# A change to a kernel

A Trainium2 kernel in Tile. Each change is traced through the code before it is run; then its result is given, and at the end why.

## The inputs

From the reference program:

~~~python
kernel_name = 'mk_hybrid_d1_jaxref_r8_52dbc0'
~~~

The reference program's inputs, by name, type and shape:

~~~text
L0_attn_a_x: float32 [4, 1024, 128]
L0_attn_a_Wq: float32 [128, 128]
L0_attn_a_Wk: float32 [128, 128]
L0_attn_a_Wv: float32 [128, 128]
L0_attn_a_Wo: float32 [128, 128]
L0_attn_b_ln_g: float32 [128]
L0_attn_b_ln_b: float32 [128]
L0_attn_b_W_in: float32 [128, 512]
L0_attn_b_conv_w: float32 [256, 4]
L0_attn_b_conv_b: float32 [256]
L0_attn_b_W_xp: float32 [256, 40]
L0_attn_b_W_dt: float32 [8, 256]
L0_attn_b_b_dt: float32 [256]
L0_attn_b_A_log: float32 [256, 16]
L0_attn_b_D_param: float32 [256]
L0_attn_b_W_out: float32 [256, 128]
L0_attn_b_res_scale: float32 [1]
L0_ffn_k0: bool [256, 512]
L0_ffn_k1: bool [512, 512]
L0_ffn_k2: bool [512, 128]
L0_ffn_s0: float32 []
L0_ffn_s1: float32 []
L0_ffn_s2: float32 []
~~~

## The kernel

This version passes the check below. Parts that the changes do not touch are left out, as marked.

~~~python
from contextlib import ExitStack, contextmanager
from itertools import chain
import concourse.bass as bass
import concourse.tile as tile
from concourse import bass_utils, mybir
from concourse._compat import with_exitstack
F32 = mybir.dt.float32
BF16 = mybir.dt.bfloat16
I32 = mybir.dt.int32
U8 = mybir.dt.uint8
F32R = mybir.dt.float32r
AF = mybir.ActivationFunctionType
ALU = mybir.AluOpType
AX = mybir.AxisListType
PSUM = bass.MemoryType.PSUM
P = 128
B, T, C = 4, 1024, 128
NP = B // 2
R = 64
NT = T // R
H, HD = 16, 8
W = 32
SCALE = HD**-0.5
NEG = -1.0e30
EPS = 1e-5
FF = 512
E, N, DC, DR = 256, 16, 4, 8
NH = E // P
CH = 512
@with_exitstack
def hybrid_kernel(ctx: ExitStack, tc: tile.TileContext, x, Wq, Wk, Wv, Wo, ln_g, ln_b, W_in, conv_w,
# ... lines 32 to 34 left out
    class InOrder:
        def __init__(self, engine):
            self.engine = engine
        def __getattr__(self, name):
            def issue(*args, **kwargs):
                ins = getattr(self.engine, name)(*args, **kwargs)
                return tc.keep_in_program_order(ins) if keep else ins
            return issue
    ve, te, sc, gp = (InOrder(e) for e in (nc.vector, nc.tensor, nc.scalar, nc.gpsimd))
    const = ctx.enter_context(tc.tile_pool(name="const", bufs=1))
    xpool = ctx.enter_context(tc.tile_pool(name="xpool", bufs=1))
    small = ctx.enter_context(tc.tile_pool(name="small", bufs=4))
    dram = ctx.enter_context(tc.tile_pool(name="dram", bufs=1, space=bass.MemoryType.DRAM))
    pools = []
    def bank(name):
        return pools[-1].tile([P, CH], F32, tag="ps", name=name)
    @contextmanager
    def banks(n):
        with tc.tile_pool(name=f"psum{len(pools)}", bufs=n, space=PSUM) as pool:
            pools.append(pool)
            yield
            pools.pop()
    xs = []
    for bp in range(NP):
        t = xpool.tile([P, NT, C], F32, tag=f"x{bp}", name=f"x{bp}")
        xs.append(t)
    def load_x(bp, cs, second):
        for c in cs:
            for b2 in range(2):
                (second if b2 else nc.sync).dma_start(
                    xs[bp][b2 * R : (b2 + 1) * R, 4 * c : 4 * c + 4, :],
                    x[2 * bp + b2].rearrange("(m r) c -> r m c", r=R)[:, 4 * c : 4 * c + 4, :],
                )
    ident = const.tile([P, P], F32, name="ident")
    prev_mask = const.tile([P, W], I32, name="prev_mask")
    own_t = const.tile([P, W], F32, name="own_t")
    prev_t = const.tile([P, W], F32, name="prev_t")
    HB = H // 2
    head_of = const.tile([P, HB], F32, name="head_of")
    k0s = const.tile([P, 2, FF], U8, name="k0s")
    k1s = const.tile([P, 4, FF], U8, name="k1s")
    k2s = const.tile([P, 4, C], U8, name="k2s")
    scal = const.tile([P, 4], F32, name="scal")
    def load_mlp():
        for t, k in ((k0s, k0), (k1s, k1), (k2s, k2)):
            nc.sync.dma_start(t, k.rearrange("(i p) f -> p i f", p=P))
        for i, s in enumerate((s0, s1, s2, res_scale)):
            nc.sync.dma_start(scal[:, i : i + 1], s.partition_broadcast(P))
    def tables(stats, scales):
        with tc.tile_pool(name="setup", bufs=1) as setup:
            row = setup.tile([P, P], I32, name="row")
            gp.iota(row, pattern=[[0, P]], base=0, channel_multiplier=1)
            col = setup.tile([P, P], I32, name="col")
# ... lines 88 to 92 left out
            eight = setup.tile([P, HB], I32, name="eight")
# ... lines 94 to 103 left out
    spread_ids = const.tile([P, 2, N], I32, name="spread_ids")
    neg = const.tile([P, 1], F32, name="neg")
    nc.gpsimd.memset(neg, NEG)
    warm = const.tile([P, 1], F32, name="warm")
    minus_half = const.tile([P, 8], F32, name="minus_half")
    nc.gpsimd.memset(minus_half, -0.5)
    one_t = const.tile([P, 1], F32, name="one_t")
    nc.gpsimd.memset(one_t, 1.0)
    among_scans = [False]
    def ln_sums(src, name, soon=False):
        n = src.shape[1]
        st = small.tile([P, n, 6], F32, tag="st", name=f"st_{name}")
        mv = small.tile([P, n, 2], F32, tag="mv", name=f"mv_{name}")
# ... lines 117 to 137 left out
    def ln_stats(src, name, soon):
        n = src.shape[1]
        mv = yield from ln_sums(src, name, soon)
        yield Piece(gp=1.7)
        rs = small.tile([P, 2, n], F32, tag="rs", name=f"rs_{name}")
        gp.tensor_scalar_add(rs[:, 0], mv[:, :, 1], EPS)
        gp.tensor_tensor(rs[:, 0], rs[:, 0], minus_half[:, :n], ALU.pow)
        gp.tensor_scalar_mul(rs[:, 1], mv[:, :, 0], -1.0)
        gp.tensor_mul(rs[:, 1], rs[:, 1], rs[:, 0])
        yield Piece()
        return rs
    def ln_apply(dst, src, scale, bias):
        for i in range(src.shape[1]):
            sc.activation(
                dst[:, i, :], src[:, i, :], AF.Identity, bias=bias[:, i : i + 1], scale=scale[:, i : i + 1]
            )
    def attention(actx):
        wp = actx.enter_context(tc.tile_pool(name="attw", bufs=1))
        ap2 = actx.enter_context(tc.tile_pool(name="att2", bufs=2))
        ap3 = actx.enter_context(tc.tile_pool(name="att3", bufs=3))
        pw = actx.enter_context(tc.tile_pool(name="attps", bufs=1, space=PSUM))
        pr = actx.enter_context(tc.tile_pool(name="attpr", bufs=5, space=PSUM))
        tiles = [(bp, m) for bp in range(NP) for m in range(NT)]
        def spare(name):
            return pr.tile([P, CH], F32, tag="pr", name=name)
        kxs = [wp.tile([P, 4, HB, P], F32, name=f"kx{i}") for i in range(2)]
        VQ = W + 4
        vbs = [wp.tile([P, 16, 4, VQ], F32, name=f"vb{i}") for i in range(2)]
        wqkv = wp.tile([P, 3, C], F32, name="wqkv")
        woT = wp.tile([P, C], F32, name="woT")
        wsrc = ap3.tile([P, 4, C], F32, name="wsrc", tag="prod")
# ... lines 169 to 174 left out
        def weights_in():
            wt = spare("wt")
            for i in range(4):
                te.transpose(wt[:, i * C : (i + 1) * C], wsrc[:, i], ident)
            sc.copy(wqkv.rearrange("p i c -> p (i c)"), wt[:, : 3 * C])
            sc.copy(woT, wt[:, 3 * C :])
        norms, sums = {}, {}
        def stats(cc, tiles_of=range(4)):
            bp, c = divmod(cc, NT // 4)
            if cc not in sums:
                sums[cc] = small.tile([P, 4, 2], F32, tag="mva", name=f"mva{cc}", bufs=2)
            mv = sums[cc]
            for i in tiles_of:
                st = small.tile([P, 6], F32, tag="sta", name=f"sta{cc}_{i}", bufs=2)
                ve.bn_stats(st, xs[bp][:, 4 * c + i, :])
                ve.bn_aggr(mv[:, i, :], st)
        def scales(cc):
            mv = sums.pop(cc)
            rs = norms[cc] = small.tile([P, 2, 4], F32, tag="rsa", name=f"rsa{cc}", bufs=2)
            gp.tensor_scalar_add(rs[:, 0], mv[:, :, 1], EPS)
            gp.tensor_tensor(rs[:, 0], rs[:, 0], minus_half[:, :4], ALU.pow)
            gp.tensor_scalar_mul(rs[:, 1], mv[:, :, 0], -1.0)
            gp.tensor_mul(rs[:, 1], rs[:, 1], rs[:, 0])
# ... lines 198 to 203 left out
        kv = [ap2.tile([P, NT, 2 * C], F32, name=f"kv{bp}", tag="kv") for bp in range(NP)]
        vS = [ap2.tile([P, C, NT], F32, name=f"vS{bp}", tag="vS") for bp in range(NP)]
        prep = {}
        def prep_steps(cc):
            bp, c = divmod(cc, NT // 4)
            yield
            xn = ap2.tile([P, 4, C], F32, name=f"xn{cc}", tag="xn")
# ... lines 211 to 221 left out
            xnT = ap2.tile([P, CH], F32, name=f"xnT{cc}", tag="xnT")
# ... lines 223 to 227 left out
            def project(i):
                pn = spare(f"pn{cc}_{i}")
                te.matmul(
                    pn[:, : 3 * C], xnT[:, i * P : (i + 1) * P], wqkv.rearrange("p i c -> p (i c)"),
                    start=True, stop=True,
                )
                return pn
            qs = ap2.tile([P, 4, C], F32, name=f"qs{cc}", tag="qs")
            def keep_rows(i, pn):
                m = 4 * c + i
                sc.copy(qs[:, i], pn[:, :C])
                sc.copy(kv[bp][:, m], pn[:, C : 3 * C])
                sc.copy(vS[bp][:, :, m], pn[:, 2 * C : 3 * C])
            yield
            kx = kxs[cc % 2]
            qT = ap2.tile([P, CH], F32, name=f"qT{cc}", tag="qT")
# ... lines 244 to 250 left out
            else:
                kT = ap2.tile([P, CH], F32, name=f"kT{cc}", tag="kT")
# ... lines 253 to 267 left out
            vd = dram.tile([4, P, C], F32, name=f"vd{cc}")
            nc.sync.dma_start(vd.rearrange("t p c -> p t c"), kv[bp][:, 4 * c : 4 * c + 4, C:])
            vr = ap2.tile([P, 16, C], F32, name=f"vr{cc}", tag="vr")
# ... lines 271 to 276 left out
        def scores(i):
# ... lines 278 to 281 left out
            ps = psum["s", i] = pw.tile([P, H, 2, W], F32, name=f"ps{i}", tag="ps")
# ... lines 283 to 298 left out
            S[i] = ap2.tile([P, H, W + NT - 1], F32, name=f"S{i}", tag="S")
        def keep_scores(i):
            sc.copy(S[i][:, :, :W], psum["s", i][:, :, 0, :])
        def product(i):
            bp, m = tiles[i]
            if m:
                prods[i] = ap3.tile([P, NT - 1, C], F32, name=f"prod{i}", tag="prod")
                gp.tensor_tensor(
                    prods[i][:, :m], kv[bp][:, :m, :C],
                    prep[i // 4][2][:, i % 4 : i % 4 + 1, :].to_broadcast([P, m, C]), ALU.mult,
                )
# ... lines 310 to 323 left out
        def softmax_scores(i):
            bp, m = tiles[i]
            n = W + m
            s = S[i]
            if m:
                ve.tensor_reduce(
                    s[:, :, W:n].rearrange("p h m -> p m h"),
                    prods.pop(i)[:, :m].rearrange("p m (h d) -> p m h d", h=H), AX.X, ALU.add,
                )
            mx = pw.tile([P, H], F32, name=f"mx{i}", tag="mx")
            ve.tensor_reduce(mx, s[:, :, :n], AX.X, ALU.max)
            ve.tensor_tensor(s[:, :, :n], s[:, :, :n], mx.unsqueeze(2).to_broadcast([P, H, n]), ALU.subtract)
        def softmax_exp(i):
            m = tiles[i][1]
            e = ap3.tile([P, H * (W + NT - 1)], F32, name=f"E{i}", tag="E")
            E[i] = e[:, : H * W], e[:, H * W : H * (W + m)].rearrange("p (h m) -> p h m", h=H)
            s = S.pop(i)
            sc.activation(
                E[i][0].rearrange("p (h k) -> p h k", h=H), s[:, :, :W], AF.Exp, scale=SCALE
            )
            if m:
                sc.activation(E[i][1], s[:, :, W : W + m], AF.Exp, scale=SCALE)
        def strided_products(i):
            bp, m = tiles[i]
            if m:
                prodv[i] = ap3.tile([P, C, NT - 1], F32, name=f"prodv{i}", tag="prod")
                gp.tensor_tensor(
                    prodv[i][:, :, :m].rearrange("p (h d) m -> p h d m", h=H),
                    vS[bp][:, :, :m].rearrange("p (h d) m -> p h d m", h=H),
                    E[i][1].unsqueeze(2).to_broadcast([P, H, HD, m]), ALU.mult,
                )
        def strided(i):
            bp, m = tiles[i]
            sums_of = outs[i] = ap2.tile([P, 4, VQ], F32, name=f"or{i}", tag="or")
            if not m:
                gp.memset(sums_of, 0.0)
            else:
                ve.tensor_reduce(
                    sums_of[:, :, :W], prodv.pop(i)[:, :, :m].rearrange("p (j c) m -> p j c m", j=4), AX.X, ALU.add
                )
                ve.tensor_reduce(
                    sums_of[:, :, W:], E[i][1].rearrange("p (j a) m -> p j a m", j=4), AX.X, ALU.add
                )
        def weights(i):
            e = E[i][0]
            pt = psum["t", i] = spare(f"pt{i}")
            for j in range(4):
                te.transpose(pt[:, j * P : (j + 1) * P], e[:, j * P : (j + 1) * P], ident)
        def weights_own(i):
            eo = ap2.tile([P, 16, W], F32, name=f"eo{i}", tag="eo")
            pt3 = psum["t", i].rearrange("p (a q) -> p a q", q=W)
            ve.tensor_tensor(eo, pt3, own_t.unsqueeze(1).to_broadcast([P, 16, W]), ALU.mult)
            ep = ap2.tile([P, 16, W], F32, name=f"ep{i}", tag="ep")
            ew[i] = eo, ep
        def weights_all(i):
            sc.copy(ew[i][1].rearrange("p a q -> p (a q)"), psum.pop(("t", i)))
        def weights_before(i):
            eo, ep = ew[i]
            gp.tensor_sub(ep, ep, eo)
        def spread_values(cc, heads):
            vr = prep[cc][3]
            for a in heads:
                rows = slice(a * W, (a + 1) * W)
                src = vr[rows].rearrange("k g (j a d) -> k (g j) a d", j=4, d=HD)
                dst = vbs[cc % 2][rows].rearrange("k g j c -> k (g j) c")[:, :, :W]
                dst = dst.rearrange("k j (a d) -> k j a d", d=HD)
                sc.copy(dst[:, :, a], src[:, :, a])
        def values(i):
            bp, m = tiles[i]
            eo, ep = (t.rearrange("p (j g) q -> p j g q", g=4) for t in ew.pop(i))
            def value(g, j):
                k, g = divmod(4 * i + g, 16)
                return vbs[k % 2][:, g, j]
            pa = spare(f"pa{i}")[:, : 4 * VQ]
            psum["a", i] = pa.rearrange("p (j c) -> p j c", j=4)
            te.matmul(
                pa, ident, outs.pop(i).rearrange("p j c -> p (j c)"), start=True, stop=False, skip_group_check=True
            )
            for j in range(4):
# ... lines 403 to 414 left out
        def divide(i):
            pa = psum.pop(("a", i))
            rden = small.tile([P, 4, 4], F32, name=f"rden{i}", tag="rden", bufs=2)
            ve.reciprocal(rden, pa[:, :, W:])
            o = outs[i] = ap2.tile([P, C], F32, name=f"o{i}", tag="o")
            ve.tensor_tensor(
                o.rearrange("p (j a d) -> p j a d", j=4, a=4),
                pa[:, :, :W].rearrange("p j (a d) -> p j a d", a=4),
                rden.unsqueeze(3).to_broadcast([P, 4, 4, HD]), ALU.mult,
            )
        def turn_out(i):
            psum["o", i] = spare(f"po{i}")
            te.transpose(psum["o", i][:, :P], outs.pop(i), ident)
        def keep_out(i):
            outs[i] = ap2.tile([P, P], F32, name=f"oT{i}", tag="oT")
            sc.copy(outs[i], psum.pop(("o", i))[:, :P])
        def project_out(i):
            psum["y", i] = spare(f"py{i}")
            te.matmul(psum["y", i][:, :C], outs.pop(i), woT, start=True, stop=True)
        def residual(i):
            bp, m = tiles[i]
            ve.tensor_add(xs[bp][:, m, :], xs[bp][:, m, :], psum.pop(("y", i))[:, :C])
        LEAD = 7
        starts = {(3 if cc == 1 else 4 * cc) - LEAD: cc for cc in range(len(tiles) // 4)}
        preps = []
        last = len(tiles)
        for i in range(-LEAD, last + 5):
            def at(k, stage):
                if 0 <= i + k < last:
                    stage(i + k)
# ... lines 445 to 469 left out
            for p in preps:
                next(p, None)
            at(-4, turn_out)
            at(-3, values)
            at(-4, keep_out)
            for p in preps:
                next(p, None)
            cc, step = divmod(i + LEAD, 4)
            if cc + 2 < last // 4:
                stats(cc + 2, range(step, step + 1))
                if step == 3:
                    scales(cc + 2)
# ... lines 482 to 488 left out
    class Piece:
        def __init__(self, banks=0, evict=False, same=False, ready=None, urgent=False, lump=False, loose=False, **us):
            self.banks, self.us, self.evict, self.same, self.ready = banks, us, evict, same, ready
            self.loose = loose
            self.urgent, self.lump = urgent, lump
        def hurries(self):
            return self.urgent() if callable(self.urgent) else self.urgent
    def fill(us, banks=1, ready=None, **more):
        return Piece(banks, pe=us, ready=ready, **more)
    def more(us):
        return Piece(pe=us, same=True)
    def urgent(**us):
        return Piece(urgent=True, **us)
    def evict(lump=False, **us):
        return Piece(evict=True, lump=lump, **us)
    class Work:
        def __init__(self, pieces):
            self.pieces = pieces
            self.held = 0
            self.since = 0.0
            self.count = 0
            self.next = next(pieces, None)
        def run(self):
            self.held = self.next.banks + (0 if self.next.evict else self.held)
            self.count += 1
            self.next = next(self.pieces, None)
        def may(self):
            return self.next is not None and (self.next.ready is None or self.next.ready())
    def weave(*works):
        while any(w.next for w in works):
            for w in works:
                if w.may():
                    w.run()
    fw = ctx.enter_context(tc.tile_pool(name="ffnw", bufs=1))
    fx = ctx.enter_context(tc.tile_pool(name="ffnx", bufs=2))
    with tc.tile_pool(name="kload", bufs=1) as kl:
        sign = fw.tile([P, 2], F32, name="sign")
        below = fw.tile([P, 2], F32, name="below")
# ... lines 527 to 529 left out
        total = fw.tile([P, 1], F32, name="total")
# ... lines 531 to 534 left out
        twice = fw.tile([P, 2], F32, name="twice")
        ve.tensor_scalar_mul(twice, sign, 2.0)
        w0 = fw.tile([P, FF], F32R, name="w0")
        diff = kl.tile([P, FF], F32, name="diff")
        ve.tensor_sub(diff, k0s[:, 0], k0s[:, 1])
        ve.tensor_scalar_mul(w0, diff, twice[:, 0:1])
        w1 = fw.tile([P, 4, FF], F32R, name="w1")
        ve.tensor_scalar(w1, k1s, twice[:, 1:2], sign[:, 1:2], ALU.mult, ALU.subtract)
        w2 = fw.tile([P, 4, C], F32R, name="w2")
        ve.tensor_scalar(w2, k2s, 2.0, -1.0, ALU.mult, ALU.add)
    waste = fw.tile([P, C], F32, name="waste")
    fed = set()
    CT = NT // 4
    HALF = CT // 2
    h1_free = [True]
    def mlp(u, tiles, split, pool, lane, own=None, soon=False, hasty=False, stats=None):
        nt = tiles.shape[1]
        cols = nt * C
        parts = 2 if split else 1
        kind = F32R if split else F32
        def wt(w):
            return w if split else w.bitcast(F32)
        def empty(dsts, srcs, relu):
            n = len(srcs)
            yield Piece(n if split else 0, evict=True, sc=0.57 * n, same=soon or hasty)
            for dst, bk in zip(dsts, srcs):
                if relu:
                    sc.activation(dst[:, 0], bk, AF.Relu)
                else:
                    sc.copy(dst[:, 0], bk)
            if split:
                yield evict(ve=0.68 * n)
                for dst, bk in zip(dsts, srcs):
# ... lines 568 to 570 left out
                    else:
                        ve.tensor_sub(dst[:, 1], bk, high)
        if stats is None:
            stats = yield from ln_stats(tiles, f"f{u}", soon)
        yield Piece(sc=1.6)
        xn = fx.tile([P, nt, C], F32, name=f"fxn{u}", tag=f"fxn{lane}", bufs=1)
        ln_apply(xn, tiles, stats[:, 0], stats[:, 1])
        yield fill(0.8)
        tp = bank(f"ftp{u}")[:, :cols]
        for i in range(nt):
            te.transpose(tp[:, i * P : (i + 1) * P], xn[:, i, :], ident)
        xnT = pool.tile([P, 2, cols], kind, name=f"fxnT{u}", tag=f"fxnT{lane}")
        yield from empty([xnT], [tp], False)
        for f0 in (0, 2):
            yield fill(1.1 if split else 1.8, 2, ready=(lambda: own or h1_free[0]) if f0 == 0 else None, loose=f0 == 2)
            if f0 == 0:
                if own:
                    h1 = own(u)
                else:
                    h1 = pool.tile([P, 4, 2, cols], kind, name=f"h1{u}", tag="h1")
                    h1 = [h1[:, f] for f in range(4)]
                    h1_free[0] = False
                h2 = pool.tile([P, 4, cols], F32, name=f"h2{u}", tag=f"h2{lane}")
            pf = [bank(f"pf{u}_{f0 + f}")[:, :cols] for f in range(2)]
            for f in range(2):
                w = wt(w0[:, (f0 + f) * P : (f0 + f + 1) * P])
                for s in range(parts):
                    te.matmul(pf[f], w, xnT[:, s], start=s == 0, stop=s == parts - 1)
            yield from empty(h1[f0 : f0 + 2], pf, True)
        for f0 in (0, 2):
            yield fill(2.05 if split else 1.8, 2, loose=f0 == 2)
            pg = [bank(f"pg{u}_{f0 + f}")[:, :cols] for f in range(2)]
            for f in range(2):
                for i in range(4):
                    if (i == 0 and f) or (i == 2 and not split):
                        yield more(2.05 if split else 1.8)
                    w = wt(w1[:, i, (f0 + f) * P : (f0 + f + 1) * P])
                    for s in range(parts):
                        te.matmul(pg[f], w, h1[i][:, s], start=i + s == 0, stop=i == 3 and s == parts - 1)
            yield evict(sc=1.2)
            for f in range(2):
                sc.activation(h2[:, f0 + f], pg[f], AF.Relu)
        if not own:
            h1_free[0] = True
        for i in range(nt):
            if i == 0:
                yield fill(2.0)
                po = bank(f"pfo{u}")[:, :cols]
            elif i == 2:
                yield more(2.0)
            for f in range(4):
                te.matmul(
                    po[:, i * C : (i + 1) * C], h2[:, f, i * P : (i + 1) * P], w2[:, f].bitcast(F32),
                    start=f == 0, stop=f == 3,
                )
        yield evict(ve=0.7)
        xc = tiles.rearrange("p m c -> p (m c)")
        ve.scalar_tensor_tensor(xc, po, total, xc, ALU.mult, ALU.add)
    def early(bp, c, *args):
        yield from mlp(f"a{bp}_{c}", xs[bp][:, 4 * c : 4 * c + 4, :], True, *args, hasty=bp == 1 and c < HALF)
        fed.add(("a", bp, c))
    def late(bp, c, *args):
        f = c // HALF
        yield Piece(ready=lambda: all(("o", b, f) in fed for b in (2 * bp, 2 * bp + 1)), same=True)
        tiles = xs[bp][:, 4 * c : 4 * c + 4, :]
        yield from mlp(f"b{bp}_{c}", tiles, True, *args)
        for b2 in range(2):
            nc.sync.dma_start(
                out[2 * bp + b2].rearrange("(m r) c -> r m c", r=R)[:, 4 * c : 4 * c + 4, :],
                tiles[b2 * R : (b2 + 1) * R],
            )
    def late_batch(b, groups, *args):
        yield Piece(ready=lambda: ("o", b, 1) in fed, same=True)
        g = slice(groups[0], groups[-1] + 1)
        tiles = own_x[b][:, g]
        stats = own_stats[b][:, :, g] if b in own_stats else None
        yield from mlp(f"c{b}_{groups[0]}", tiles, True, *args, soon=True, stats=stats)
        nc.sync.dma_start(out[b, T // 2 :].rearrange("(g p) c -> p g c", p=P)[:, g], tiles)
    mw = ctx.enter_context(tc.tile_pool(name="mamw", bufs=1))
    mn = ctx.enter_context(tc.tile_pool(name="mamn", bufs=2))
    f1 = ctx.enter_context(tc.tile_pool(name="ffn1", bufs=1))
    def vec(name, src, n):
        t = mw.tile([P, n], F32, name=name)
        nc.gpsimd.dma_start(t, src.rearrange("(h p) -> p h", p=P))
        return t
    g_t, b_t = vec("ln_g", ln_g, 1), vec("ln_b", ln_b, 1)
    cb_t, bdt_t, dp_t = vec("cb", conv_b, NH), vec("bdt", b_dt, NH), vec("dp", D_param, NH)
    w_in = mw.tile([P, 2 * E], F32, name="w_in")
    nc.sync.dma_start(w_in, W_in)
    w_xp = mw.tile([P, NH, 6 * N + DR], F32, name="w_xp")
    xp = W_xp.rearrange("(h p) r -> p h r", p=P)
    for i in range(3):
        nc.gpsimd.dma_start(w_xp[:, :, 2 * N * i : 2 * N * (i + 1)], xp[:, :, DR:])
    nc.gpsimd.dma_start(w_xp[:, :, 6 * N :], xp[:, :, :DR])
    w_dt = mw.tile([6 * N + DR, E], F32, name="w_dt")
    nc.gpsimd.dma_start(w_dt[6 * N :, :], W_dt)
    a_t = mw.tile([P, NH, N], F32, name="a_t")
# ... lines 668 to 670 left out
    w_out = mw.tile([P, NH, C], F32, name="w_out")
    nc.sync.dma_start(w_out, W_out.rearrange("(h p) c -> p h c", p=P))
    gp.tensor_scalar_mul(w_out, w_out, scal[:, 3:4])
    w_conv = mw.tile([P, DC, E], F32, name="w_conv")
    with tc.tile_pool(name="cload", bufs=1) as cl:
        taps = cl.tile([P, E, DC], F32, name="taps")
        nc.sync.dma_start(taps, conv_w.partition_broadcast(P))
        ve.tensor_mul(
            w_conv, w_in[:, :E].unsqueeze(1).to_broadcast([P, DC, E]), taps.rearrange("p e k -> p k e")
        )
    skip_d = mw.tile([P, NH, P], F32, name="skip_d")
    for h in range(NH):
        gp.tensor_scalar_mul(skip_d[:, h], ident, dp_t[:, h : h + 1])
    carry = [mw.tile([P, NH, N], F32, name=f"carry{b2}") for b2 in range(2)]
    spread = mw.tile([P, N, P], BF16, name="spread")
    minus_i = mw.tile([4 * N, 4 * N], BF16, name="minus_i")
    ve.tensor_scalar_mul(minus_i, ident[: 4 * N, : 4 * N], -1.0)
    parts_in_order = [(b, f) for bp in range(NP) for f in range(2) for b in (2 * bp, 2 * bp + 1)]
    order_of = {k: i for i, k in enumerate(parts_in_order)}
    units = [(b, f, n) for b, f in parts_in_order for n in range(N)]
    PER = N
    mamba_in, mamba_pre, prepared = {}, {}, set()
    now = [0]
    def mamba_norm(bp, c):
        u = f"{bp}_{c}"
        f = c // HALF
        tiles = xs[bp][:, 4 * c : 4 * c + 4, :]
        before = order_of[2 * bp, f] - 4
        yield Piece(
            same=True, ready=lambda: ("a", bp, c) in fed and (before < 0 or (*parts_in_order[before + 1], 0) in prepared)
        )
        mv = yield from ln_sums(tiles, f"z{u}", soon=bp == 0)
        yield Piece(gp=2.7)
        rs = small.tile([P, 5, 4], F32, tag="rs2", name=f"rs_z{u}", bufs=2)
        gp.tensor_scalar_add(rs[:, 0], mv[:, :, 1], EPS)
        gp.tensor_scalar(rs[:, 1], mv[:, :, 1], 1.0 + EPS, EPS * EPS, ALU.mult, ALU.add)
        both = rs[:, 0:2].rearrange("p a n -> p (a n)")
        gp.tensor_tensor(both, both, minus_half, ALU.pow)
        gp.tensor_scalar_mul(rs[:, 4], mv[:, :, 0], -1.0)
        gp.tensor_mul(rs[:, 2:4], rs[:, 0:2], rs[:, 4:5].to_broadcast([P, 2, 4]))
        gp.tensor_scalar_add(rs[:, 0], rs[:, 0], 1.0)
        yield Piece()
        yield Piece(sc=1.6)
        xn = fx.tile([P, 4, C], F32, name=f"mxn{u}", tag="mxn", bufs=1)
        ln_apply(xn, tiles, rs[:, 1], rs[:, 3])
        if c % HALF == 0:
            to = mamba_in[bp, f] = mn.tile([P, 2, DC - 1 + CH], F32, name=f"mxnT{bp}_{f}", tag="mxnT")
            if f:
                gp.tensor_copy(to[:, :, : DC - 1], mamba_in[bp, 0][:, :, CH:])
            else:
                gp.memset(to[:, :, : DC - 1], 0.0)
        yield fill(0.8)
        tp = bank(f"mtp{u}")
        for i in range(4):
            te.transpose(tp[:, i * P : (i + 1) * P], xn[:, i, :], ident)
        yield Piece(sc=1.6, same=True)
        ln_apply(tiles, tiles, rs[:, 0], rs[:, 2])
        yield evict(sc=0.6)
        t0 = DC - 1 + c % HALF * 4 * R
        sc.activation(
            mamba_in[bp, f][:, :, t0 : t0 + 4 * R].rearrange("p b (m r) -> p m b r", r=R),
            tp.rearrange("p (m b r) -> p m b r", b=2, r=R), AF.Identity, bias=b_t, scale=g_t,
        )
        fed.add(("n", bp, c))
    def gate_of(v, gate, xnT):
        yield fill(1.8, 2, loose=True)
        pz = [bank(f"pz{v}_{h}") for h in range(NH)]
        for h in range(NH):
            te.matmul(pz[h], w_in[:, E + h * P : E + (h + 1) * P], xnT[:, DC - 1 :], start=True, stop=True)
        yield evict(lump=True, sc=3.8)
        for h in range(NH):
            sc.activation(gate[:, h], pz[h], AF.Silu)
    def mamba_pre_half(b, f):
        bp, b2, place = b // 2, b % 2, order_of[b, f]
        yield Piece(
            ready=lambda: all(("n", bp, c) in fed for c in range(f * HALF, (f + 1) * HALF))
            and (place < 4 or ("o", *parts_in_order[place - 4]) in fed),
            same=True,
        )
        v = f"{b}_{f}"
        xnT = mamba_in[bp, f][:, b2, :]
        gate = m2.tile([P, NH, CH], F32, name=f"gate{v}", tag="gate", bufs=4)
        if place:
            yield from gate_of(v, gate, xnT)
        yield Piece(same=True, ready=lambda: place < 3 or now[0] >= (place - 2) * PER + 3)
        def late():
            return now[0] >= (place - 1) * PER - 1
        def hurry():
            return now[0] >= place * PER - 8
        def urgent(**us):
            return Piece(urgent=hurry, **us)
        u2 = m2.tile([P, NH, CH], F32, name=f"u2{v}", tag="u2", bufs=3)
        for h in range(NH):
            for k in range(DC):
                if h + k == 0:
                    yield fill(1.8, 2, urgent=hurry, loose=True)
                    pc = [bank(f"pc{v}_{h}") for h in range(NH)]
                elif k % 2 == 0:
                    yield Piece(pe=1.8, urgent=hurry)
# ... lines 770 to 772 left out
        yield evict(lump=True, sc=3.9)
        for h in range(NH):
            sc.activation(u2[:, h], pc[h], AF.Silu, bias=cb_t[:, h : h + 1])
        yield Piece(same=True, ready=lambda: place < 2 or late())
        dt = m2.tile([P, NH, CH], F32, name=f"dt{v}", tag="dt")
        du = m2.tile([P, NH, CH], F32, name=f"du{v}", tag="du")
        bc = m2.tile([6 * N, CH], BF16, name=f"bc{v}", tag="bc")
        bd = dram.tile([N, CH], F32, name=f"bd{v}")
        dtl = m1.tile([6 * N + DR, CH], F32, name=f"dtl{v}", tag="dtl")
        mamba_pre[b, f] = gate, u2, dt, du, bc, bd
        yield urgent()
        yield fill(1.8, urgent=hurry)
        px = bank(f"px{v}")
        for h in range(NH):
            te.matmul(px[: 6 * N + DR], w_xp[:, h], u2[:, h], start=h == 0, stop=h == NH - 1)
        res = dtl
        w = m1.tile([N, CH], F32, name=f"w{v}", tag="w")
# ... lines 790 to 794 left out
        else:
            yield Piece(1, evict=True, sc=1.8)
            sc.copy(bc, px[: 6 * N])
        sc.copy(dtl[6 * N :], px[6 * N : 6 * N + DR])
        sc.copy(w, px[:N])
        nc.sync.dma_start(bd, w)
        prepared.add((b, f, "b"))
        if not place:
            sc.copy(bc[: 4 * N], res[: 4 * N])
        else:
            for rows in (4 * N, 2 * N):
                yield urgent(pe=0.5)
                te.matmul(
                    px[:rows], minus_i[:rows, :rows], bc[:rows], start=False, stop=True, skip_group_check=True
                )
                yield Piece(1 if rows == 4 * N else 0, evict=True, sc=0.6)
                sc.copy(bc[:rows], px[:rows])
        yield fill(1.8, 2, urgent=hurry)
        pd = [bank(f"pd{v}_{h}") for h in range(NH)]
        for h in range(NH):
            te.matmul(pd[h], w_dt[6 * N :, h * P : (h + 1) * P], dtl[6 * N :], start=True, stop=True)
        yield evict(lump=True, sc=3.9)
# ... lines 817 to 820 left out
        yield urgent(sc=0 if place else 0.6)
        if not place:
            sc.copy(bc[: 2 * N], res[: 2 * N])
        for h in range(NH):
            yield urgent(gp=1.3)
            gp.tensor_mul(du[:, h], dt[:, h], u2[:, h])
            prepared.add((b, f, h))
        if not place:
            yield from gate_of(v, gate, xnT)
    def mamba_out(bp, f):
        pair = [(2 * bp + b2, f) for b2 in range(2)]
        yield Piece(ready=lambda: all(("g", *k) in fed for k in pair), same=True)
        for q in range(HALF):
            yield fill(2.0)
            po = bank(f"pmo{bp}_{f}{q}")
            for b2 in range(2):
                if b2:
                    yield more(2.0)
                gate = mamba_pre[pair[b2]][0]
                for i in range(4):
                    t0 = (4 * q + i) * R
                    for h in range(NH):
                        te.matmul(
                            po[b2 * R : (b2 + 1) * R, i * C : (i + 1) * C], gate[:, h, t0 : t0 + R], w_out[:, h],
                            start=h == 0, stop=h == NH - 1,
                        )
            yield evict(ve=0.7)
            c = f * HALF + q
            xc = xs[bp][:, 4 * c : 4 * c + 4, :].rearrange("p m c -> p (m c)")
            ve.tensor_add(xc, xc, po)
        fed.update(("o", *k) for k in pair)
    own_x, own_stats = {}, {}
    def mamba_out_own(b):
        yield Piece(ready=lambda: ("g", b, 1) in fed, same=True)
        gate = mamba_pre[b, 1][0]
        rows = slice((b % 2) * R, (b % 2 + 1) * R)
        final = b == B - 1
        own_x[b] = fx.tile([P, 4, C], F32, name=f"ox{b}", tag="ox_last" if final else "mxn", bufs=1)
        yield fill(2.1)
        po = bank(f"pmo{b}_own")
        for g in range(4):
            if g == 2:
                yield more(2.1)
            cols = slice(g * C, (g + 1) * C)
            for h in range(NH):
                te.matmul(
                    po[:, cols], gate[:, h, g * P : (g + 1) * P], w_out[:, h], start=h == 0, stop=False,
                    skip_group_check=True,
                )
            for k in range(2):
                te.matmul(
                    po[k * R : (k + 1) * R, cols], ident[rows, rows], xs[b // 2][rows, NT // 2 + 2 * g + k, :],
                    start=False, stop=True, skip_group_check=True,
                )
        yield evict(sc=0.6)
        if final:
            st = small.tile([P, 4, 6], F32, tag="st", name="st_last")
            mv = small.tile([P, 4, 2], F32, tag="mv", name="mv_last")
            for g in range(4):
                ve.bn_stats(st[:, g], po[:, g * C : (g + 1) * C])
            for g in range(4):
                ve.bn_aggr(mv[:, g], st[:, g])
            rs = own_stats[b] = small.tile([P, 2, 4], F32, tag="rs", name="rs_last")
            gp.tensor_scalar_add(rs[:, 0], mv[:, :, 1], EPS)
            gp.tensor_tensor(rs[:, 0], rs[:, 0], minus_half[:, :4], ALU.pow)
            ve.scalar_tensor_tensor(rs[:, 1], mv[:, :, 0], -1.0, rs[:, 0], ALU.mult, ALU.mult)
        sc.copy(own_x[b].rearrange("p g c -> p (g c)"), po)
        fed.add(("o", b, 1))
    def scans(wide, ready):
        bss, dbs, das, hss = {}, {}, {}, {}
        py = {}
        last = len(units) - 1
        def load_b(i):
            if i <= last and i % 2 == 0:
                b, f, n = units[i]
                ready(b, f, "b")
                bss[i] = m2.tile([P, 2, CH], F32, name=f"bs{i}", tag="bs", bufs=2)
                nc.sync.dma_start(bss[i], mamba_pre[b, f][5][n : n + 2, :].partition_broadcast(P))
        def drive(i):
            if i <= last:
                b, f, n = units[i]
                ready(b, f, NH - 1)
                dbs[i] = m2.tile([P, NH, CH], F32, name=f"db{i}", tag="db", bufs=3)
                bs = bss[i - n % 2][:, n % 2]
                gp.tensor_tensor(dbs[i], mamba_pre[b, f][3], bs.unsqueeze(1).to_broadcast([P, NH, CH]), ALU.mult)
        def decay(i, h):
            if i <= last:
                b, f, n = units[i]
                das[i, h] = wide.tile([P, CH], F32, name=f"da{i}_{h}", tag="da", bufs=2)
                sc.activation(das[i, h], mamba_pre[b, f][2][:, h], AF.Exp, scale=a_t[:, h, n : n + 1])
        def fold(i):
            h = i % 2
            k = i - 2 - h
            if 0 <= k <= last:
                gp.tensor_add(hss[k + 1][:, h], hss[k + 1][:, h], hss[k][:, h])
        def total(i):
            h = 1 - i % 2
            k = i - 3 - h
            if not 0 <= k <= last:
                return
            b, f, n = units[k]
            if n == 0:
                py[b, f, h] = wide.tile([P, CH], F32, name=f"pys{b}_{f}{h}", tag=f"pys{h}")
                te.matmul(py[b, f, h], skip_d[:, h], mamba_pre[b, f][1][:, h], start=True, stop=False)
            te.matmul(py[b, f, h], ident, hss[k + 1][:, h], start=False, stop=n == N - 2)
        def gated(i):
            h = i % 2
            k = i - 4 - h
            if not 0 <= k <= last:
                return False
            b, f, n = units[k]
            if n == N - 2:
                gate = mamba_pre[b, f][0]
                ve.tensor_mul(gate[:, h], gate[:, h], py.pop((b, f, h)))
                if h == NH - 1:
                    fed.add(("g", b, f))
            return n == N - 2
        done = {}
        def after(*keys):
            return [done.get(k, 0.0) for k in keys]
# ... lines 941 to 948 left out
        for i, (b, f, n) in enumerate(units):
# ... lines 950 to 956 left out
            pc = wide.tile([P, CH], F32, name=f"pcc{i}", tag="pcc")
            te.matmul(pc, spread[: 6 * N, n, :], mamba_pre[b, f][4], start=True, stop=True)
            done["pcc", i] = spend("pe", 0.4, *after(("hc", i - 1)))
            hs = m2.tile([P, NH, CH], F32, name=f"hs{i}", tag="hs")
            db = dbs.pop(i)
            for h in range(NH):
                first = carry[b % 2][:, h, n : n + 1] if f else 0.0
                ve.tensor_tensor_scan(hs[:, h], das.pop((i, h)), db[:, h], first, ALU.mult, ALU.add)
                done["hs", i, h] = spend("ve", 1.235 if f else 1.175, *after(("da", i, h), ("db", i)))
            decay(i + 1, 0)
# ... lines 967 to 969 left out
            if f == 0:
                sc.copy(carry[b % 2][:, :, n : n + 1], hs[:, :, CH - 1 :])
            decay(i + 1, 1)
            done["da", i + 1, 1] = spend("sc", 0.67 if f else 0.86, *after(("hs", i, 1)))
            if gated(i):
                spend("ve", 0.68, *after(("sum", i - 1)))
            hss[i] = m2.tile([P, NH, CH], F32, name=f"hc{i}", tag="hc", bufs=6)
# ... lines 977 to 986 left out
    SPARE = 3
    times = dict(pe=0.0, ve=0.0, sc=0.0, gp=0.0)
    works = []
    def spend(engine, us, *others):
        times[engine] = max(times[engine], *others, 0.0) + us
        return times[engine]
    def ends(w):
        t, found, waits = 0.0 if w.next.loose else w.since, {}, False
        for k, us in w.next.us.items():
            waits = waits or (k == "ve" and t > max(times[k], found.get(k, 0.0)) + 0.1)
            t = found[k] = max(times[k], t) + us
        return found, waits
    def issue(w):
        for k, us in w.next.us.items():
            owed[k] -= us
        found, _ = ends(w)
        times.update(found)
        if found:
            w.since = max(w.since, max(found.values()) + 0.1)
        w.run()
    RATES = {"pe": 2.9, "ve": 1.2, "sc": 2.4, "gp": 1.2}
    owed = dict.fromkeys(RATES, 0.0)
    emptied = set()
    def evictions(lumps=True, forced=False):
        emptied.clear()
        for w in works:
            while w.next is not None and w.next.evict and (lumps or not w.next.lump):
                if not forced and (ends(w)[1] or any(w.since > times[k] + 0.8 for k in w.next.us)):
                    break
                hasty = w.next.same
                issue(w)
                emptied.add(w)
                if w.held and not hasty:
                    break
    def pieces(until, lumps=True):
        forced = not until
        evictions(lumps, forced)
        for k, rate in RATES.items():
            owed[k] = min(max(owed[k], -2 * rate) + (0 if forced else rate / 2), rate / 2)
        left = SPARE - sum(w.held for w in works)
        for w in works[:-2] + sorted(works[-2:], key=lambda w: w.count):
            moved = w in emptied and now[0] < len(units) - 10
            while w.may() and not w.next.evict and w.next.banks <= left:
                if moved and not w.next.same and not (forced and w in emptied):
                    break
                if not (forced or w.next.hurries()):
                    if any(us and owed[k] <= 0 for k, us in w.next.us.items()):
                        break
                    if "pe" in w.next.us and ends(w)[0]["pe"] > until:
                        break
                left -= w.next.banks
                issue(w)
                moved = True
            if forced and moved:
                break
    def ready(*part):
        while part not in prepared:
            pieces(None)
    def stream(*kinds):
        for k in kinds:
            yield from k
    work = ExitStack()
    m1 = work.enter_context(tc.tile_pool(name="mam1", bufs=1))
    m2 = work.enter_context(tc.tile_pool(name="mam2", bufs=2))
    def in_scan_buffers(u):
        return [m2.tile([P, 2, CH], F32R, name=f"h1{u}_{f}", tag="hc", bufs=6) for f in range(4)]
    first_half = range(HALF)
    second_half = range(HALF, CT)
    lanes = [
        Work(stream(
            early(0, lane, f1, lane, *[in_scan_buffers] * lane),
            early(0, 2 + lane, f1, lane),
            early(1, lane, f1, lane),
            early(1, 2 + lane, f1, lane),
            *(late(0, 2 * q + lane, f1, lane) for q in range(CT // 2)),
            late(1, lane, f1, lane),
            *(late_batch(B - 2, range(4), f1, lane) for _ in range(lane, 1)),
        ))
        for lane in range(2)
    ]
    with banks(8):
        first = [
            Work(stream(*(mamba_norm(0, c) for c in first_half))),
            Work(mamba_pre_half(*parts_in_order[0])),
        ]
        turn = 0
        while (*parts_in_order[0], NH - 1) not in prepared:
            turn += 1
            if turn == 12:
                ve.tensor_tensor(
                    spread,
                    spread_ids[:, 0].unsqueeze(2).to_broadcast([P, N, P]),
                    spread_ids[:, 1].unsqueeze(2).to_broadcast([P, N, P]),
                    ALU.is_equal,
                )
            wanted = first[-1].may() and "pe" in first[-1].next.us
            for w in first + ([] if wanted else lanes):
                if w.may():
                    w.run()
        for w in lanes:
            while w.next.evict or w.held:
                w.run()
    with banks(SPARE), tc.tile_pool(name="wide", bufs=1, space=PSUM) as wide:
        keep.append(True)
        works.extend([
            first[-1],
            Work(stream(*(mamba_pre_half(*k) for k in parts_in_order[1:]))),
            Work(stream(*(mamba_norm(0, c) for c in second_half), *(mamba_norm(1, c) for c in range(CT)))),
            Work(stream(mamba_out(0, 0), mamba_out(0, 1), mamba_out(1, 0), mamba_out_own(B - 2))),
            *lanes,
        ])
        among_scans[0] = True
        scans(wide, ready)
        among_scans[0] = False
        works.insert(0, Work(mamba_out_own(B - 1)))
        while any(w.next for w in works):
            able = [
                w for w in works if w.may() and (w.next.evict or w.next.banks <= SPARE - sum(v.held for v in works))
            ]
            issue(min(able, key=lambda w: max(ends(w)[0].values(), default=w.since)))
        keep.clear()
    with banks(8):
        work.close()
        with tc.tile_pool(name="ffn_last", bufs=1) as pool:
            def own(u):
                return [pool.tile([P, 2, 2 * C], F32R, name=f"h1{u}_{f}", tag=f"h1{u}_{f}") for f in range(4)]
            weave(*(Work(late_batch(B - 1, range(2 * k, 2 * k + 2), pool, k, own)) for k in range(2)))
_INS = ["L0_attn_a_x", "L0_attn_a_Wq", "L0_attn_a_Wk", "L0_attn_a_Wv", "L0_attn_a_Wo",
        "L0_attn_b_ln_g", "L0_attn_b_ln_b", "L0_attn_b_W_in", "L0_attn_b_conv_w", "L0_attn_b_conv_b",
        "L0_attn_b_W_xp", "L0_attn_b_W_dt", "L0_attn_b_b_dt", "L0_attn_b_A_log", "L0_attn_b_D_param",
        "L0_attn_b_W_out", "L0_attn_b_res_scale", "L0_ffn_k0", "L0_ffn_k1", "L0_ffn_k2",
        "L0_ffn_s0", "L0_ffn_s1", "L0_ffn_s2"]
def kernel(**inputs):
    import numpy as np
    import concourse.bacc as bacc
    nc = bacc.Bacc("TRN2", target_bir_lowering=False, num_devices=1)
    arrays, args = {}, []
    for name in _INS:
        a = np.ascontiguousarray(inputs[name])
        if a.ndim == 0:
            a = a.reshape(1)
        arrays[f"in_{name}_dram"] = a
        args.append(nc.dram_tensor(f"in_{name}_dram", a.shape, mybir.dt.from_np(a.dtype), kind="ExternalInput").ap())
    args.append(nc.dram_tensor("out_0_dram", (B, T, C), F32, kind="ExternalOutput").ap())
    with tile.TileContext(nc) as tc:
        hybrid_kernel(tc, *args)
    r = bass_utils.run_bass_kernel_spmd(nc, [arrays], core_ids=[0])
    return r.results[0]["out_0_dram"]
~~~

## The check

Each version is built for the chip and then run in the instruction-level simulator with its race detector on. The run must end, and the outputs must be finite and agree with the reference within bounds. A version can fail by a data race, a semaphore race, a deadlock, NaN or inf, wrong values, a read of memory that it has not written, or a refusal by the build. The simulator fills memory that was never written with NaN and refuses most reads of bytes that still belong to an earlier tile. Tile gives a tile its slot at its first write; tiles of one tag take their slots in the order in which the code first writes them, while other ready work may be reordered; a deadlock over slots is found when the kernel is built.

## Change 1, to the kernel above

~~~diff
--- before.py
+++ after.py
@@ -639,13 +639,14 @@
                 out[2 * bp + b2].rearrange("(m r) c -> r m c", r=R)[:, 4 * c : 4 * c + 4, :],
                 tiles[b2 * R : (b2 + 1) * R],
             )
-    def late_batch(b, groups, *args):
-        yield Piece(ready=lambda: ("o", b, 1) in fed, same=True)
+    def late_batch(b, f, groups, *args):
+        yield Piece(ready=lambda: ("o", b, f) in fed, same=True)
         g = slice(groups[0], groups[-1] + 1)
-        tiles = own_x[b][:, g]
-        stats = own_stats[b][:, :, g] if b in own_stats else None
-        yield from mlp(f"c{b}_{groups[0]}", tiles, True, *args, soon=True, stats=stats)
-        nc.sync.dma_start(out[b, T // 2 :].rearrange("(g p) c -> p g c", p=P)[:, g], tiles)
+        tiles = own_x[b, f][:, g]
+        stats = own_stats[b, f][:, :, g] if (b, f) in own_stats else None
+        yield from mlp(f"c{b}_{f}{groups[0]}", tiles, True, *args, soon=bool(f), stats=stats)
+        to = out[b, f * (T // 2) : (f + 1) * (T // 2)].rearrange("(g p) c -> p g c", p=P)
+        nc.sync.dma_start(to[:, g], tiles)
     mw = ctx.enter_context(tc.tile_pool(name="mamw", bufs=1))
     mn = ctx.enter_context(tc.tile_pool(name="mamn", bufs=2))
     f1 = ctx.enter_context(tc.tile_pool(name="ffn1", bufs=1))
@@ -850,14 +851,14 @@
             ve.tensor_add(xc, xc, po)
         fed.update(("o", *k) for k in pair)
     own_x, own_stats = {}, {}
-    def mamba_out_own(b):
-        yield Piece(ready=lambda: ("g", b, 1) in fed, same=True)
-        gate = mamba_pre[b, 1][0]
+    def mamba_out_own(b, f):
+        yield Piece(ready=lambda: ("g", b, f) in fed and ("n", 1, CT - 1) in fed, same=True)
+        gate = mamba_pre[b, f][0]
         rows = slice((b % 2) * R, (b % 2 + 1) * R)
-        final = b == B - 1
-        own_x[b] = fx.tile([P, 4, C], F32, name=f"ox{b}", tag="ox_last" if final else "mxn", bufs=1)
+        final = b == B - 1 and f == 1
+        own_x[b, f] = fx.tile([P, 4, C], F32, name=f"ox{b}_{f}", tag="mxn" if b == B - 2 else "ox", bufs=1)
         yield fill(2.1)
-        po = bank(f"pmo{b}_own")
+        po = bank(f"pmo{b}_{f}own")
         for g in range(4):
             if g == 2:
                 yield more(2.1)
@@ -869,7 +870,7 @@
                 )
             for k in range(2):
                 te.matmul(
-                    po[k * R : (k + 1) * R, cols], ident[rows, rows], xs[b // 2][rows, NT // 2 + 2 * g + k, :],
+                    po[k * R : (k + 1) * R, cols], ident[rows, rows], xs[b // 2][rows, f * (NT // 2) + 2 * g + k, :],
                     start=False, stop=True, skip_group_check=True,
                 )
         yield evict(sc=0.6)
@@ -880,12 +881,12 @@
                 ve.bn_stats(st[:, g], po[:, g * C : (g + 1) * C])
             for g in range(4):
                 ve.bn_aggr(mv[:, g], st[:, g])
-            rs = own_stats[b] = small.tile([P, 2, 4], F32, tag="rs", name="rs_last")
+            rs = own_stats[b, f] = small.tile([P, 2, 4], F32, tag="rs", name="rs_last")
             gp.tensor_scalar_add(rs[:, 0], mv[:, :, 1], EPS)
             gp.tensor_tensor(rs[:, 0], rs[:, 0], minus_half[:, :4], ALU.pow)
             ve.scalar_tensor_tensor(rs[:, 1], mv[:, :, 0], -1.0, rs[:, 0], ALU.mult, ALU.mult)
-        sc.copy(own_x[b].rearrange("p g c -> p (g c)"), po)
-        fed.add(("o", b, 1))
+        sc.copy(own_x[b, f].rearrange("p g c -> p (g c)"), po)
+        fed.add(("o", b, f))
     def scans(wide, ready):
         bss, dbs, das, hss = {}, {}, {}, {}
         py = {}
@@ -1059,8 +1060,8 @@
             early(1, lane, f1, lane),
             early(1, 2 + lane, f1, lane),
             *(late(0, 2 * q + lane, f1, lane) for q in range(CT // 2)),
-            late(1, lane, f1, lane),
-            *(late_batch(B - 2, range(4), f1, lane) for _ in range(lane, 1)),
+            late_batch(B - 2 + lane, 0, range(4), f1, lane),
+            late_batch(B - 2, 1, range(2 * lane, 2 * lane + 2), f1, lane),
         ))
         for lane in range(2)
     ]
@@ -1092,13 +1093,13 @@
             first[-1],
             Work(stream(*(mamba_pre_half(*k) for k in parts_in_order[1:]))),
             Work(stream(*(mamba_norm(0, c) for c in second_half), *(mamba_norm(1, c) for c in range(CT)))),
-            Work(stream(mamba_out(0, 0), mamba_out(0, 1), mamba_out(1, 0), mamba_out_own(B - 2))),
+            Work(stream(mamba_out(0, 0), mamba_out(0, 1), *(mamba_out_own(*k) for k in parts_in_order[4:-1]))),
             *lanes,
         ])
         among_scans[0] = True
         scans(wide, ready)
         among_scans[0] = False
-        works.insert(0, Work(mamba_out_own(B - 1)))
+        works.insert(0, Work(mamba_out_own(B - 1, 1)))
         while any(w.next for w in works):
             able = [
                 w for w in works if w.may() and (w.next.evict or w.next.banks <= SPARE - sum(v.held for v in works))
@@ -1110,7 +1111,7 @@
         with tc.tile_pool(name="ffn_last", bufs=1) as pool:
             def own(u):
                 return [pool.tile([P, 2, 2 * C], F32R, name=f"h1{u}_{f}", tag=f"h1{u}_{f}") for f in range(4)]
-            weave(*(Work(late_batch(B - 1, range(2 * k, 2 * k + 2), pool, k, own)) for k in range(2)))
+            weave(*(Work(late_batch(B - 1, 1, range(2 * k, 2 * k + 2), pool, k, own)) for k in range(2)))
 _INS = ["L0_attn_a_x", "L0_attn_a_Wq", "L0_attn_a_Wk", "L0_attn_a_Wv", "L0_attn_a_Wo",
         "L0_attn_b_ln_g", "L0_attn_b_ln_b", "L0_attn_b_W_in", "L0_attn_b_conv_w", "L0_attn_b_conv_b",
         "L0_attn_b_W_xp", "L0_attn_b_W_dt", "L0_attn_b_b_dt", "L0_attn_b_A_log", "L0_attn_b_D_param",
~~~

### Trace

1. Hunks in diff order.
- `late_batch` gains `f`: ready key `("o", b, f)`, `own_x[b, f]`, `own_stats[b, f]`, `soon=bool(f)`, store to `out[b, f*512:(f+1)*512]`.
- `mamba_out_own` gains `f`: ready adds `("n", 1, CT - 1)`; `gate = mamba_pre[b, f][0]`; `final` only for (3,1); tag "mxn" for b=2, "ox" for b=3, `bufs=1`, pool `fx`.
- Residual matmul index becomes `f * (NT // 2) + 2 * g + k`.
- Dict keys and the `fed.add` key become `(b, f)`.
- Lanes: lane L ends with `late_batch(2+L, 0, range(4))`, then `late_batch(2, 1, range(2L, 2L+2))`.
- The output work replaces `mamba_out(1, 0)` and `mamba_out_own(B - 2)` by `mamba_out_own` over `parts_in_order[4:-1]`.
- Last calls pass `f = 1`.

2. Parts. NT=16, CT=4, HALF=2. `parts_in_order` = (0,0),(1,0),(0,1),(1,1),(2,0),(3,0),(2,1),(3,1). Slice `[4:-1]` gives (2,0),(3,0),(2,1); (3,1) follows after the scans. Part p scans in units 16p..16p+15: (2,0) 64–79, (3,0) 80–95, (2,1) 96–111, (3,1) 112–127.

3. Are indices right? Gate column t in part f is token 512f+t. For group g, `gate[:, h, g*P:(g+1)*P]` gives tokens 512f+128g+p. The residual for rows k*64..k*64+63 comes from tile m = 8f+2g+k, token 64m+r = 512f+128g+64k+r, which matches. First case f=0,g=0,k=0: m=0; last case f=1,g=3,k=1: m=15 < 16. The store `(g p) c -> p g c` on `out[b, f*512:...]` puts group g at 512f+128g+p. Indices agree.

4. Is `out` covered once? `late(0, c)` for c = lane, 2+lane covers batches 0 and 1. (2,0) all four groups by lane 0; (3,0) by lane 1; (2,1) groups 0–1 and 2–3 split over lanes; (3,1) by the final `weave`. No gap, no overlap.

5. Does the residual still hold the right data? `xs[1]` tiles 0–7 were updated by `mamba_out(1, 0)` before; now they are only read. Their content is set by `ln_apply(tiles, tiles, rs[:, 0], rs[:, 2])` in `mamba_norm`, traced before `fed.add(("n", bp, c))`, and the norms of one work run in order, so `("n", 1, 3)` in `fed` puts all four before the read. Nothing later reads `xs[1]` expecting the mixed value, since `late(1, ...)` is gone.

6. PSUM group in `po`. `start=h == 0` for group g clears the bank's written bits; the Trainium skill, PSUM — Partial Sum Buffer, states bits are cleared, not data. Group g−1 is finished by then, its k=0,1 matmuls already issued, and matmuls complete in program order. Within g the h=0 matmul sets bits on all 128 partitions of `cols`, so the k matmuls add. The new `f` changes no flag.

7. Tag "mxn", one slot. Order of first writes: norm tiles `mxn1_0..mxn1_3`, `ox2_0`, `ox2_1`. The added ready condition places `ox2_0` after the last norm's transposes. `ox2_1` is written by `sc.copy(own_x[b, f]..., po)` and needs `ox2_0` released: after lane 0's `ln_apply`, the final `ve.scalar_tensor_tensor(xc, po, total, xc, ...)` and the store. No ready condition in `mamba_out_own` enforces that the readers are traced first. Is the order broken? `("g", 2, 0)` is fed when `gated` has k=78, h=1, so i=83; `("g", 2, 1)` at k=110, i=115. Lane 0 has about 30 units for one `mlp`, provided it has finished `late(0, 2)`, which became ready after ("g",1,1) near i=67. One `mlp` needs about 0.8+2.2+8.2+4 ≈ 15 µs of PE; `RATES["pe"]` 2.9 adds half per `pieces` call. How often `pieces` is called is left out.

8. Tag "ox", one slot: `ox3_0` then `ox3_1`. `("g", 3, 0)` is fed at k=94, i=99; `mamba_out_own(3, 0)` then needs about 4.2 µs PE. Lane 1's `late_batch(3, 0)` can start near unit 101 and has until unit 127, plus the tail for ("g",3,1), which needs i=131. Competition: lane 0 is then idle until about 116, and `mamba_pre_half(3, 1)` runs ahead of it in `works`. Lane 1 has some 26 units for 15 µs PE. The shared `h1` is gated by `h1_free[0]`; (2,1) batches begin only near 116, and lane 1's half only after its (3,0) batch. If lane 1 were still in (3,0) after the scans, `sc.copy` into `ox3_1` could be traced before lane 1's last eviction and store, and under `keep_in_program_order` ScalarE would block ahead of the lane's remaining ScalarE work, a build-time cycle. The count of units makes that unlikely.

9. Gate tag, `bufs=4`, and the wait removed with `mamba_out(1, 0)`. `mamba_pre_half` at place p≥4 waits for `("o", *parts_in_order[place - 4])`: place 7 needs ("o",1,1), from `mamba_out(0, 1)`, unchanged. No pre-half needs ("o",2,0) or later. Gates 4–7 are the last four allocations, so none is reused while `mamba_out_own` reads it.

10. Trace-time stall? `("n", 1, 3)` requires `("a", 1, 3)` and, with before = 6−4 = 2, `(1,1,0)` in `prepared`. Neither depends on `mamba_out_own`. Lanes feed ("a",1,3) before their `late` calls. `("n",1,3)` is required anyway for pre-half (2,1). In the tail loop, the lanes wait on ("o",2,1), which the output work feeds once a bank is free; held banks are released by evict pieces, which are always `able`.

11. Sizes in the split batches. `late_batch(2, 1, range(0,2))`: nt=2, cols=256; tags `fxn{lane}`, `fxnT{lane}`, `h1`, `h2{lane}` are sized to the larger nt=4 tile. `minus_half[:, :n]` with n=2 is in range. Both lanes write disjoint group ranges of `ox2_1`, each under its own `ln_stats`. The `po` loop with nt=2 never reaches `i == 2`. `stats` is None for all but (3,1), whose `own_stats[3, 1]` is written under `final`. With f=0, `soon=False` reaches `ln_sums` and `empty`, partly left out; `late` passed the default False with nt=4, and `same=soon or hasty` only steers pacing.

12. Space. "ox_last" becomes "ox", still one slot of 4·128·4 = 2 KiB; "mxn" is unchanged. No SBUF or PSUM growth. New operands are the same engine and memory pairs: ScalarE copy PSUM→SBUF, sync DMA SBUF→DRAM with a contiguous last dimension. The in-place write to `tiles` and the following store share the tile, so Tile orders them.

13. Weighing. Values, coverage and accumulation hold (steps 3–6), and space does not grow. The only open fault is a slot cycle on "ox" or "mxn" (steps 7–8), possible rather than certain, and dependent on pacing partly left out. The riskiest new access is `sc.copy(own_x[b, f]..., po)` into the reused single slot; against the norm tiles it is closed by `("n", 1, CT - 1) in fed`, and against the earlier batch by `("g", b, f) in fed`, which comes 32 units after the previous user's gate. The forecast is a pass, with deadlock at build as the next most likely result.

Verdict before the run: it passes the check (chance of passing: 72 in 100).

### Result

The version deadlocked.

~~~text
DeadlockException: Deadlock detected!
Tile ox2_1_7888 (needed by I-7968, InstTensorCopy from kernel.py::40) is waiting for a slot of tag 'mxn' of pool 'ffnx' (bufs=1); all of that tag's slots are held by ox2_0_6926.
Tile bs126_8115 (needed by I-8116, InstDMACopy from kernel.py::899) is waiting for a slot of tag 'bs' of pool 'mam2' (bufs=2); all of that tag's slots are held by bs122_7984, bs124_8047.
Tile pfc3_00_0_8013 (needed by I-8015, InstMatmult from kernel.py::40) is waiting for a slot of tag 'ps' of pool 'psum0' (bufs=3); all of that tag's slots are held by pgc2_00_2_7969, pgc2_00_3_7970, pmo2_1own_7923.
If the tiles on a line above must be live at the same time, raise bufs= for their tag or give some of them another tag.
  line 1132, in kernel: with tile.TileContext(nc) as tc:
~~~

## Trying a fix

Step 7 found this fault. I-7968, the `sc.copy` into `ox2_1`, waits for the single "mxn" slot held by `ox2_0`, while banks `pgc2_00_2` and `pgc2_00_3` show lane 0's reader batch unfinished. Step 8's "ox" pair has the same gap; a readiness key closes both without space.

~~~diff
--- before.py
+++ after.py
@@ -648,4 +648,5 @@
         to = out[b, f * (T // 2) : (f + 1) * (T // 2)].rearrange("(g p) c -> p g c", p=P)
         nc.sync.dma_start(to[:, g], tiles)
+        fed.add(("c", b, f))
     mw = ctx.enter_context(tc.tile_pool(name="mamw", bufs=1))
     mn = ctx.enter_context(tc.tile_pool(name="mamn", bufs=2))
@@ -853,5 +854,7 @@
     own_x, own_stats = {}, {}
     def mamba_out_own(b, f):
-        yield Piece(ready=lambda: ("g", b, f) in fed and ("n", 1, CT - 1) in fed, same=True)
+        yield Piece(
+            ready=lambda: ("g", b, f) in fed and ("n", 1, CT - 1) in fed and (not f or ("c", b, 0) in fed), same=True
+        )
         gate = mamba_pre[b, f][0]
         rows = slice((b % 2) * R, (b % 2 + 1) * R)
~~~

Key `("c", b, 0)` enters `fed` only after the batch's last update and store are traced, so every reader of `ox2_0` or `ox3_0` precedes the copy that reuses its slot. The waiting output work holds no bank, and neither first-half batch depends on a second-half output, so no cycle of readiness arises. Space is unchanged. The remaining risk is a second fault in the later batches or in left-out pacing lines, which the first deadlock could have hidden. Chance of passing: 86 in 100.

The patched version passed the check.

The run confirms that the reported deadlock is gone and that no second fault showed behind it; it settles nothing about the chip. The key `("c", b, 0)` cures the fault: reader batches are traced before the copy that reuses their slot, and the split batches, tags and space of the change stay. The "ox" deadlock never appeared in a message, so guarding that pair rests on the code.

## Why change 1 failed

By Tile's slot rule, the first write of `ox2_1` must wait for the last use of `ox2_0`. Under `keep_in_program_order` that use cannot depend on a ScalarE instruction traced behind the copy, such as the Relu of the `pg` banks. The Trainium skill, PSUM — Partial Sum Buffer, states that ScalarE's queue is strict FIFO. The original kernel had one own tile in "mxn", and `("g", 2, 1)` implied that the norms were already traced.

On a chip. The build stops while the instructions are being ordered, so no program exists and nothing reaches a chip.

The trace in hindsight. Step 7 found the gap, "No ready condition in `mamba_out_own` enforces that the readers are traced first", then left it open. Step 13 closed it with `("g", b, f) in fed`, "32 units after the previous user's gate". The counts 83, 99, 115 and 131 are right, but that key marks scan progress, not the release of `ox2_0`.

The margin assumed that lane 0 starts near unit 83. The printed code puts `*lanes` last in `works`, shares one `h1` through `h1_free[0]`, and makes `late(0, 2)` and `late(0, 3)` wait for `("g", 1, 1)` near unit 67. With no line closing the gap, deadlock should have ranked first, although the exact pacing is left out.

Step 8's "lane 0 is then idle until about 116" is false: the copy I-7968 is traced after `gated(115)` feeds `("g", 2, 1)`, and lane 0 was still in `c2_00`, since `pgc2_00_2_7969` is numbered after that copy. Its "Lane 1 has some 26 units for 15 µs PE" fails too: lane 1's first `pf` bank, `pfc3_00_0_8013`, comes after that copy. The fault step 8 feared, `ox3_1` after `ox3_0`, was not reported; the patched version guards it with `("c", 3, 0)`.

To carry over. When a change puts a second tile into a `bufs=1` tag inside a region issued in program order, find the condition that holds its first write back until the earlier tile's last access has been traced. A margin estimated from pacing does not replace that condition.
